# A change to a kernel

A Trainium2 kernel in Tile. Each change is traced through the code before it is run; then its result is given, and at the end why.

## The inputs

From the reference program:

~~~python
kernel_name = 'mk_adaln_d1_jaxref_r4_555c22'
~~~

The reference program's inputs, by name, type and shape:

~~~text
L0_attn_x: float32 [4, 512, 512]
L0_attn_Wq: float32 [512, 2048]
L0_attn_bq: float32 [2048]
L0_attn_Wk: float32 [512, 2048]
L0_attn_bk: float32 [2048]
L0_attn_Wv: float32 [512, 2048]
L0_attn_bv: float32 [2048]
L0_attn_Wo: float32 [2048, 512]
L0_attn_bo: float32 [512]
L0_ffn_gate_weight: float32 [8, 512]
L0_ffn_w_gate: float32 [8, 352, 512]
L0_ffn_w_up: float32 [8, 352, 512]
L0_ffn_w_down: float32 [8, 512, 352]
L0_ffn_sw_gate: float32 [704, 512]
L0_ffn_sw_up: float32 [704, 512]
L0_ffn_sw_down: float32 [512, 704]
L0_c: float32 [4, 512]
L0_wmod: float32 [512, 3072]
~~~

## The kernel

This version passes the check below. Parts that the changes do not touch are left out, as marked.

~~~python
from contextlib import ExitStack
import concourse.bass as bass
import concourse.tile as tile
from concourse import mybir
from concourse._compat import with_exitstack
from concourse.masks import make_causal_mask, make_identity
F32 = mybir.dt.float32
AF = mybir.ActivationFunctionType
ALU = mybir.AluOpType
AX = mybir.AxisListType
PSUM = bass.MemoryType.PSUM
P = 128
B, S, D = 4, 512, 512
H, DH = 16, 128
NE, F, NSH = 8, 352, 2
NC = D // P
NTB = S // P
GH = 4
NG = H // GH
HW = S // 2
QT = S // H
FCH = [(0, 128), (128, 128), (256, 96)]
FS = NSH * F
SCH = [(i * P, min(P, FS - i * P)) for i in range(-(-FS // P))]
EW = 2 * NC * F + len(FCH) * D
SW = 2 * NC * FS + len(SCH) * D
EGU = 2 * NC * F
TOPK = 2
CAP = B * S
NT = TOPK * B * S // P + NE - 1
NFILL = 15
NROW = NE * CAP + (NE - 1) * P
I32 = mybir.dt.int32
MASKED = -3.0e38
EPS = 1e-5
SA, CA, GA, SB, CB, GB = range(6)
# ... lines 37 to 55 left out
):
    nc = tc.nc
    qscale = DH**-0.5
    ENG = mybir.EngineType
    const = ctx.enter_context(tc.tile_pool(name="const", bufs=1))
    psum = ctx.enter_context(tc.tile_pool(name="psum", bufs=2, space=PSUM))
    small = ctx.enter_context(tc.tile_pool(name="small", bufs=4))
    work = ctx.enter_context(tc.tile_pool(name="work", bufs=2))
    banks = ExitStack()
    attention = True
    psum2 = banks.enter_context(tc.tile_pool(name="psum2", bufs=1, space=PSUM))
    def bank(tag, name):
        if tag in ("ps", "pt"):
            return psum.tile([P, 512], F32, tag=tag, name=name)
        bufs = {"w": 3, "po": 1}.get(tag) if attention else 2
        return psum2.tile([P, 512], F32, tag=tag, bufs=bufs, name=name)
    ident = const.tile([P, P], F32, name="ident")
    make_identity(nc, ident)
    cmask = const.tile([P, P], F32, name="cmask")
    make_causal_mask(nc, cmask, mask_val=MASKED)
    ones = const.tile([P, P], F32, name="ones")
    nc.gpsimd.memset(ones, 1.0)
    before = const.tile([P, P], F32, name="before")
    nc.gpsimd.affine_select(
        out=before,
        in_=ones,
        compare_op=ALU.is_gt,
        fill=0.0,
        base=0,
        pattern=[[1, P]],
        channel_multiplier=-1,
    )
    rank = const.tile([P, NE], F32, name="rank")
    slot0 = const.tile([P, NE], F32, name="slot0")
    full = const.tile([P, B * NTB], F32, name="full")
    ltri = const.tile([P, NE, NE], F32, name="ltri")
    tileno = const.tile([P, NT], F32, name="tileno")
# ... lines 93 to 101 left out
    nothing = const.tile([P, P], F32, name="nothing")
    nc.gpsimd.memset(nothing, 0.0)
    dram = ctx.enter_context(tc.tile_pool(name="dram", bufs=1, space=bass.MemoryType.DRAM))
    xs = dram.tile([NROW, D], F32, name="xs")
    ys = dram.tile([NT * P, D], F32, name="ys")
    cT = const.tile([P, NC, B], F32, name="cT")
    nc.sync.dma_start(out=cT, in_=cond)
    bqT = const.tile([P, H], F32, name="bqT")
    bkT = const.tile([P, H], F32, name="bkT")
    bvT = const.tile([P, H], F32, name="bvT")
    gwT = const.tile([P, NC, NE], F32, name="gwT")
    mod = const.tile([P, 2, NC, B], F32, name="mod")
    hots = [const.tile([P, B * NTB, NE], F32, name=f"hots_{k}") for k in range(TOPK)]
    cw = [const.tile([P, B * NTB], F32, name=f"cw_{k}") for k in range(TOPK)]
    slots = [const.tile([P, B * NTB], I32, name=f"slots_{k}") for k in range(TOPK)]
    at = const.tile([P, B * NTB, NE], F32, name="at")
    seen = const.tile([P, B * NTB + 1, NE], F32, name="seen")
    nc.gpsimd.memset(seen[:, 0, :], 0.0)
    xr = dram.tile([B - 1, P, NTB * D], F32, name="xr")
    h2 = dram.tile([B, P, NC * S], F32, name="h2")
    xres = {}
    mod_rows = dram.tile([6, B, D], F32, name="mod_rows")
    cs = small.tile([P, NC, B], F32, tag="cs", bufs=1, name="cs")
    nc.scalar.activation(cs, cT, AF.Silu)
    def load_wmod(pool, tag, sec):
        wm = pool.tile([P, NC, D], F32, tag=tag, bufs=2 if tag == "kT" else 1, name=f"wm_{sec}")
        nc.sync.dma_start(
            out=wm,
            in_=wmod[:, sec * D : (sec + 1) * D].rearrange("(c p) n -> p c n", p=P),
        )
        return wm
    def modulate(sec, wm):
        pm = bank("ps", f"pm_{sec}")[:B, :]
        for c in range(NC):
            nc.tensor.matmul(
                pm, lhsT=cs[:, c, :], rhs=wm[:, c, :], start=(c == 0), stop=(c == NC - 1)
            )
        row = work.tile([B, D], F32, tag="gy", name=f"row_{sec}")
        if sec in (CA, CB):
            nc.vector.tensor_scalar_add(row, pm, 1.0)
        elif sec in (SA, SB):
            nc.vector.tensor_copy(row, pm)
        else:
            sgn = work.tile([B, D], F32, tag="gy", name=f"sgn_{sec}")
            nc.vector.tensor_scalar(sgn, pm, 0.0, 2.0, op0=ALU.is_ge, op1=ALU.mult)
            nc.vector.tensor_scalar_mul(row, pm, -1.0)
            nc.vector.tensor_max(row, row, pm)
            nc.vector.tensor_scalar_max(row, row, 0.25)
            nc.vector.tensor_scalar_add(sgn, sgn, -1.0)
            nc.vector.tensor_mul(row, row, sgn)
        if sec in (SA, CA):
            pt = bank("pt", f"pmt_{sec}")
            for c in range(NC):
                nc.tensor.transpose(
                    pt[:, c * B : (c + 1) * B], row[:, c * P : (c + 1) * P], ident[:B, :B]
                )
            nc.vector.tensor_copy(
                mod[:, sec].rearrange("p c b -> p (c b)"), pt[:, : NC * B]
            )
        else:
            nc.sync.dma_start(out=mod_rows[sec], in_=row)
    def spread(dst, sec, b=None):
        if b is None:
            src = mod_rows[sec].unsqueeze(0).to_broadcast([P, B, D])
        else:
            src = mod_rows[sec, b : b + 1, :].to_broadcast([P, D])
        nc.sync.dma_start(out=dst, in_=src)
    right = ExitStack()
    left = ExitStack()
    h2s = {}
    def normed(b, n):
        if n == 1:
            src = xh = late["first"]
        else:
            src = xres[b]
            xh = work.tile([P, NTB, D], F32, tag="xh", bufs=1, name=f"xh_{n}_{b}")
            rows = [
                work.tile([P, D], F32, tag=f"rows{k}", bufs=1, name=f"rows{k}_{b}")
                for k in range(2)
            ]
            spread(rows[0], CB, b)
            spread(rows[1], SB, b)
        mv = small.tile([P, NTB, 2], F32, tag="mv", name=f"mv_{n}_{b}")
        for t in range(NTB):
            st = small.tile([P, 6], F32, tag="st", name=f"st_{n}_{b}_{t}")
            nc.vector.bn_stats(st, src[:, t, :])
            nc.vector.bn_aggr(mv[:, t, :], st)
            if t == 1:
                yield
        rstd = small.tile([P, NTB], F32, tag="rstd", name=f"rstd_{n}_{b}")
        nc.vector.tensor_scalar_add(rstd, mv[:, :, 1], EPS)
        nc.vector.reciprocal(rstd, rstd)
        nc.scalar.activation(rstd, rstd, AF.Sqrt)
        yield
        for t in range(NTB):
            nc.vector.tensor_scalar(
                xh[:, t, :],
                src[:, t, :],
                mv[:, t, 0:1],
                rstd[:, t : t + 1],
                op0=ALU.subtract,
                op1=ALU.mult,
            )
            if n == 2:
                nc.vector.tensor_mul(xh[:, t, :], xh[:, t, :], rows[0])
                nc.gpsimd.tensor_add(xh[:, t, :], xh[:, t, :], rows[1])
            if t == 1:
                yield
        late[b] = xh
    def turned_block(b, n, xh, c):
        pt = bank("pt", f"pln_{n}_{b}_{c}")
        for t in range(NTB):
            nc.tensor.transpose(
                pt[:, t * P : (t + 1) * P], xh[:, t, c * P : (c + 1) * P], ident
            )
        return pt
    def turn(b, c, xh, dst):
        pt = turned_block(b, 1, xh, c)
        kh, c2 = divmod(c, 2)
        dst = dst[:, 2 * kh : 2 * kh + 2, c2, :]
        pt = pt.rearrange("p (s w) -> p s w", s=2)
        scale, shift = mod[:, CA, c, b : b + 1], mod[:, SA, c, b : b + 1]
        if c2 == 0:
            nc.scalar.activation(dst, pt, AF.Identity, bias=shift, scale=scale)
        else:
            nc.vector.tensor_scalar(
                dst, pt, scale, shift, op0=ALU.mult, op1=ALU.add
            )
    def bc(a):
        return a.unsqueeze(2).to_broadcast([P, NTB, NE])
    def route(b, xh):
        def t8(tag):
            return small.tile([P, NTB, NE], F32, tag=tag, bufs=2, name=f"{tag}_{b}")
        def t1(tag):
            return small.tile([P, NTB], F32, tag=tag, bufs=2, name=f"{tag}_{b}")
        sc, red = t8("sc"), t1("red")
        hTs = {}
        def logits(c):
            pl = bank("w" if attention else "po", f"prt_{b}_{c}")[:, : NTB * NE]
            for t in range(NTB):
                nc.tensor.matmul(
# ... lines 243 to 249 left out
            if c == 0:
                nc.vector.tensor_copy(sc, pl)
            else:
                nc.vector.tensor_add(sc, sc, pl)
        for c in range(NC):
            pt = turned_block(b, 2, xh, c)
            if b + 1 < B:
                hTs[c] = work.tile([P, S], F32, tag="gy", name=f"hT_{b}_{c}")
            else:
                hTs[c] = h2s[b][:, c, :]
            nc.scalar.copy(hTs[c], pt)
            if b + 1 < B:
                nc.sync.dma_start(out=h2[b, :, c * S : (c + 1) * S], in_=hTs[c])
            if c > 0:
                logits(c - 1)
            yield
        logits(NC - 1)
        nc.vector.tensor_reduce(red, sc, AX.X, ALU.max)
        nc.vector.tensor_tensor(sc, sc, bc(red), ALU.subtract)
        nc.scalar.activation(sc, sc, AF.Exp)
        nc.vector.tensor_reduce(red, sc, AX.X, ALU.add)
        nc.vector.reciprocal(red, red)
        nc.vector.tensor_tensor(sc, sc, bc(red), ALU.mult)
        blks = slice(b * NTB, (b + 1) * NTB)
        def top(k):
            best, first = t1(f"m{k}"), t1(f"f{k}")
            hot = hots[k][:, blks, :]
            nc.vector.tensor_reduce(best, sc, AX.X, ALU.max)
            nc.vector.tensor_tensor(hot, sc, bc(best), ALU.is_equal)
            nc.vector.tensor_tensor(
                hot, hot, rank.unsqueeze(1).to_broadcast([P, NTB, NE]), ALU.mult
            )
            nc.vector.tensor_reduce(first, hot, AX.X, ALU.max)
            nc.vector.tensor_tensor(hot, hot, bc(first), ALU.is_equal)
            return best, hot
        m1, hot1 = top(0)
        nc.vector.scalar_tensor_tensor(
            sc, hot1, -2.0, sc, op0=ALU.mult, op1=ALU.add
        )
        m2, hot2 = top(1)
        den = t1("den")
        nc.vector.tensor_add(den, m1, m2)
        nc.vector.tensor_scalar_add(den, den, 1e-20)
# ... lines 293 to 295 left out
        yield
        hit = t8("hit")
        nc.vector.tensor_add(hit, hot1, hot2)
        for t in range(NTB):
            k = b * NTB + t
            nc.vector.tensor_add(seen[:, k + 1, :], seen[:, k, :], hit[:, t, :])
        pr = bank("pt", f"prk_{b}")[:, : NTB * NE]
        nc.tensor.matmul(
            pr, lhsT=before, rhs=hit.rearrange("p t e -> p (t e)"), start=True, stop=False
        )
        nc.tensor.matmul(
            pr,
            lhsT=ones,
# ... lines 309 to 312 left out
        nc.vector.tensor_tensor(
            at[:, blks, :],
            pr.rearrange("p (t e) -> p t e", e=NE),
            slot0.unsqueeze(1).to_broadcast([P, NTB, NE]),
            ALU.add,
        )
        for k, hot in ((0, hot1), (1, hot2)):
            mine, slot = t8("mine"), t1("slot")
            nc.vector.tensor_mul(mine, hot, at[:, blks, :])
            nc.vector.tensor_reduce(slot, mine, AX.X, ALU.add)
            nc.vector.tensor_copy(slots[k][:, blks], slot)
            for t in range(NTB):
                sent = nc.gpsimd.indirect_dma_start(
# ... lines 326 to 328 left out
                    ),
                    in_=xh[:, t, :],
                    in_offset=None,
                )
# ... lines 333 to 335 left out
    def plan_tiles(shp):
        def t(tag, *dims, dt=F32):
            return shp.tile([P, *dims], dt, tag=tag, name=tag)
        def over(a, n):
            return a.unsqueeze(1).to_broadcast([P, n, a.shape[1]])
        def each(a, n):
            return a.unsqueeze(2).to_broadcast([P, a.shape[1], n])
        pn = bank("pt", "pn")[:, :NE]
        nc.tensor.matmul(pn, lhsT=ones, rhs=seen[:, B * NTB, :], start=True, stop=True)
        count = t("count", NE)
        nc.vector.tensor_copy(count, pn)
        begun = t("begun", NE, B * NTB)
        nc.vector.tensor_tensor(
            begun, each(count, B * NTB), over(full, NE), ALU.is_gt
        )
        tiles = t("tiles", NE)
        nc.vector.tensor_reduce(tiles, begun, AX.X, ALU.add)
        upto = t("upto", NE, NE)
        nc.vector.tensor_tensor(upto, ltri, over(tiles, NE), ALU.mult)
        ends = t("ends", NE)
        nc.vector.tensor_reduce(ends, upto, AX.X, ALU.add)
        past = t("past", NT, NE)
        nc.vector.tensor_tensor(past, each(tileno, NE), over(ends, NT), ALU.is_ge)
        which = t("which", NT)
        nc.vector.tensor_reduce(which, past, AX.X, ALU.add)
        nc.vector.tensor_scalar_min(which, which, float(NE - 1))
        expert_of = t("expert_of", NT, dt=I32)
        nc.vector.tensor_copy(expert_of, which)
        step = t("step", NE)
        nc.vector.tensor_scalar(
            step, tiles, float(-P), float(CAP), op0=ALU.mult, op1=ALU.add
        )
        nc.vector.tensor_tensor(past, past, over(step, NT), ALU.mult)
        nc.vector.tensor_reduce(which, past, AX.X, ALU.add)
        nc.vector.scalar_tensor_tensor(
            which, tileno, float(P), which, op0=ALU.mult, op1=ALU.add
        )
        row_of = t("row_of", NT, dt=I32)
        nc.vector.tensor_copy(row_of, which)
        move = t("move", NE)
        nc.vector.tensor_sub(move, ends, tiles)
        nc.vector.scalar_tensor_tensor(
            move, move, float(P), slot0, op0=ALU.mult, op1=ALU.subtract
        )
        nc.vector.tensor_add(at, at, over(move, B * NTB))
        rows = []
        for k in range(TOPK):
            mine, row, found = t("mine", B * NTB, NE), t("row", B * NTB), t(f"rows{k}", B * NTB, dt=I32)
            nc.vector.tensor_mul(mine, hots[k], at)
            nc.vector.tensor_reduce(row, mine, AX.X, ALU.add)
            nc.vector.tensor_copy(found, row)
            rows.append(found)
        return expert_of, row_of, rows
    PROD = [(0, 0), (1, 2), (6, 3), (3, 6), (4, 1), (5, 5), (2, 4)]
    def sums_of_a(eng, w):
        eng.tensor_add(w[:, 4], w[:, 2], w[:, 3])
        eng.tensor_sub(w[:, 2], w[:, 0], w[:, 2])
        eng.tensor_sub(w[:, 5], w[:, 4], w[:, 0])
        eng.tensor_sub(w[:, 6], w[:, 1], w[:, 5])
    def sums_of_b(eng, w):
        eng.tensor_sub(w[:, 4], w[:, 3], w[:, 1])
        eng.tensor_sub(w[:, 1], w[:, 1], w[:, 0])
        eng.tensor_sub(w[:, 5], w[:, 3], w[:, 1])
        eng.tensor_sub(w[:, 6], w[:, 5], w[:, 2])
    att = left.enter_context(tc.tile_pool(name="att", bufs=2))
    wts = right.enter_context(tc.tile_pool(name="wts", bufs=2, side="right"))
    def seven(name, n, mm, take):
        def product(k):
            w = bank("w", f"w{k}_{name}")[:, :n]
            mm(k - 1, w)
            return w
        def tmp(k):
            return att.tile(
                [P, n], F32, tag=f"{k}_{n}", bufs=1, name=f"{k}_{name}"
            )
        p1, u2, u3 = (tmp(k) for k in ("p1", "u2", "u3"))
        p5 = tmp("p5") if "p5" in take else None
        take["p1"](p1, product(1))
        yield
        take["11"](product(2), p1)
        yield
        take["u2"](u2, product(6), p1)
        yield
        take["u3"](u3, product(7), u2)
        yield
        w5 = product(5)
        if "p5" in take:
            take["p5"](p5, w5)
        take["22"](p5 if "p5" in take else w5, u3)
        u4 = None
        if "u4" in take:
            u4 = tmp("u4")
            take["u4"](u4, p5 if "p5" in take else w5, u2)
        yield
        take["21"](product(4), u3)
        yield
        take["12"](product(3), *((p5, u2) if u4 is None else (u4,)))
    sbk = const.tile([P, H], F32, name="sbk")
    dbk = const.tile([P, H // 2], F32, name="dbk")
    dbq = const.tile([P, H // 2], F32, name="dbq")
    def load_wq(j):
        w = wts.tile([P, 7, 2, DH], F32, tag="wq", name="wq")
        nc.sync.dma_start(out=w[:, :4].rearrange("p q c n -> p (q c n)"), in_=wq[j])
        sums_of_a(nc.gpsimd, w)
        return w
    def load_wk(i):
        w = wts.tile([P, 7, 2, DH], F32, tag="wk", name="wk")
        nc.sync.dma_start(out=w[:, :4].rearrange("p q c n -> p (q c n)"), in_=wk[i])
        sums_of_a(nc.gpsimd, w)
        return w
    def load_wv(g):
        w = wts.tile([P, 7, 2, 2 * DH], F32, tag="wv", bufs=1, name="wv")
        nc.sync.dma_start(out=w[:, :4].rearrange("p q c n -> p (q c n)"), in_=wv[g])
        sums_of_a(nc.gpsimd, w)
        return w
    def load_wo(b, g):
        w = att.tile([P, 2, 7, HW], F32, tag="wo", bufs=1, name=f"wo_{b}_{g}")
        nc.sync.dma_start(
            out=w[:, :, :4, :].rearrange("p h q n -> p h (q n)"),
            in_=wo[g].rearrange("p (h q) -> p h q", h=2),
        )
        nc.gpsimd.tensor_mul(
            w[:, :, :4, :].rearrange("p h (k s) n -> p h k (s n)", k=2),
            w[:, :, :4, :].rearrange("p h (k s) n -> p h k (s n)", k=2),
            ga_bc[b].unsqueeze(1).unsqueeze(1).to_broadcast([P, 2, 2, D]),
        )
        sums_of_b(nc.gpsimd, w.rearrange("p h q n -> p q h n"))
        return w
    def project_q(b, j, w, qT):
        def mm(i, dst):
            sa, sb_ = PROD[i]
            for c in range(2):
                nc.tensor.matmul(
                    dst,
                    lhsT=w[:, sa, c, :],
                    rhs=h7[b][:, sb_, c, :],
                    start=c == 0,
                    stop=c == 1,
                )
        tokens = qT.rearrange("p (t j) -> p t j", j=H)
        def out(r, s):
            return tokens[:, s * HW : (s + 1) * HW, j + r * (H // 2)]
        bias, d = bqT[:, j : j + 1], dbq[:, j : j + 1]
        yield from seven(
            f"q_{b}_{j}",
            HW,
            mm,
            {
                "p1": lambda o, p: nc.scalar.activation(o, p, AF.Identity, bias=bias),
                "u2": lambda o, p, u: nc.vector.tensor_add(o, p, u),
                "u3": lambda o, p, u: nc.vector.scalar_tensor_tensor(
                    o, p, d, u, op0=ALU.add, op1=ALU.add
                ),
                "22": lambda p, u3: nc.vector.tensor_add(out(1, 1), p, u3),
                "u4": lambda o, p, u2: nc.vector.tensor_add(o, p, u2),
                "21": lambda p, u3: nc.vector.tensor_sub(out(1, 0), u3, p),
                "11": lambda p, p1: nc.vector.tensor_add(out(0, 0), p, p1),
                "12": lambda p, u4: nc.vector.tensor_add(out(0, 1), p, u4),
            },
        )
    def project_k(b, g, ws2, kT):
        def mm(k, dst):
            sa, sb_ = PROD[k]
            for q in range(2):
                for c in range(2):
                    nc.tensor.matmul(
                        dst[:, q * HW : (q + 1) * HW],
                        lhsT=ws2[q][:, sa, c, :],
                        rhs=h7[b][:, sb_, c, :],
                        start=q == 0 and c == 0,
                        stop=q == 1 and c == 1,
                    )
        def out(r, s):
            return kT[:, :, r, s * HW : (s + 1) * HW]
        def by_pair(a):
            return a.rearrange("p (q n) -> p q n", q=2)
        def biased(o, p, biases, scale):
            for q in range(2):
                nc.scalar.activation(
                    o[:, q], p[:, q], AF.Identity, bias=biases[q], scale=scale
                )
        def add(o, p, u, scale=qscale):
            nc.vector.scalar_tensor_tensor(
                o, by_pair(p), scale, by_pair(u), op0=ALU.mult, op1=ALU.add
            )
# ... lines 521 to 523 left out
        def u3(o, p, u):
            biased(by_pair(o), by_pair(p), d, qscale)
            nc.gpsimd.tensor_add(o, o, u)
# ... lines 527 to 539 left out
                "u4": lambda o, p5, u2: nc.gpsimd.tensor_add(o, p5, u2),
# ... lines 541 to 544 left out
    def halves(a):
        return a.rearrange("p (t n) -> p t n", t=2)
    def project_v(b, g, w, v):
        def mm(k, dst):
            sa, sb_ = PROD[k]
            for t2 in range(2):
                for c in range(2):
                    nc.tensor.matmul(
                        dst[:, t2 * HW : (t2 + 1) * HW],
                        lhsT=h7[b][:, sb_, c, t2 * P : (t2 + 1) * P],
                        rhs=w[:, sa, c, :],
                        start=t2 == 0 and c == 0,
                        stop=t2 == 1 and c == 1,
                    )
        def out(r, s):
            return v[:, 2 * s : 2 * s + 2, r * HW : (r + 1) * HW]
# ... lines 561 to 573 left out
                "u4": lambda o, p5, u2: nc.gpsimd.tensor_add(o, p5, u2),
# ... lines 575 to 578 left out
    def project_out(b, g, oSs, w):
        def mm(k, dst):
            sa, sb_ = PROD[k]
            for t2 in range(2):
                for hp in range(2):
                    nc.tensor.matmul(
                        dst[:, t2 * HW : (t2 + 1) * HW],
                        lhsT=oSs[hp][:, sa, t2 * P : (t2 + 1) * P],
                        rhs=w[:, hp, sb_, :],
                        start=t2 == 0 and hp == 0,
                        stop=t2 == 1 and hp == 1,
                    )
        def into(r, s):
            return xres[b][:, 2 * r : 2 * r + 2, s * HW : (s + 1) * HW]
        def add(eng, r, s, *terms):
            for t in terms:
                eng.tensor_add(into(r, s), into(r, s), halves(t))
        def last(p, p5, u2):
            add(nc.vector, 0, 1, p)
            add(nc.gpsimd, 0, 1, p5, u2)
        def less(p, u3):
            nc.vector.tensor_sub(into(1, 0), into(1, 0), halves(p))
            add(nc.gpsimd, 1, 0, u3)
        def first(p, p1):
            add(nc.vector, 0, 0, p)
            add(nc.gpsimd, 0, 0, p1)
        yield from seven(
# ... lines 606 to 608 left out
            {
                "p1": lambda o, p: nc.scalar.copy(o, p),
                "u2": lambda o, p, u: nc.vector.tensor_add(o, p, u),
                "u3": lambda o, p, u: nc.vector.tensor_add(o, p, u),
# ... lines 613 to 619 left out
    QO = [i * (i + 1) // 2 * P for i in range(NTB)]
    KO = [0, 512, 896, 1152]
    def scores(name, u, h, qT, kT, prob):
        rsum = small.tile([P, NTB], F32, tag="rsum", name=f"rsum_{name}")
        for i in range(NTB):
# ... lines 625 to 635 left out
            nmax = small.tile([P, 1], F32, tag="nmax", name=f"nmax_{name}_{i}")
# ... lines 637 to 641 left out
            if i + 1 == NTB:
                nc.vector.reciprocal(rsum, rsum)
                for k in range(NTB):
                    blk = prob[:, QO[k] : QO[k] + (k + 1) * P]
                    nc.scalar.mul(blk, blk, rsum[:, k : k + 1])
            else:
                yield
    def attend(name, u, h, prob, v, oS):
        probT = att.tile([P, 10 * P], F32, tag="probT", bufs=1, name=f"probT_{name}")
        for js in ((0,), (1,), (2, 3)):
            pt = bank("pt", f"ppt_{name}_{js[0]}")
            at = 0
            for j in js:
                for i in range(j, NTB):
                    nc.tensor.transpose(
                        pt[:, at : at + P],
                        prob[:, QO[i] + j * P : QO[i] + (j + 1) * P],
                        ident,
                    )
                    at += P
            dst = probT[:, KO[js[0]] : KO[js[0]] + at]
            if js[0] != 1:
                nc.vector.tensor_copy(dst, pt[:, :at])
            else:
                nc.scalar.copy(dst, pt[:, :at])
            yield
        po = bank("po", f"po_{name}")
        for j in range(NTB):
            nc.tensor.matmul(
                po[:, j * P :],
                lhsT=v()[:, j, u * DH : (u + 1) * DH],
                rhs=probT[:, KO[j] : KO[j] + (NTB - j) * P],
                start=(j == 0),
                stop=(j == NTB - 1),
            )
        nc.scalar.activation(
            oS[:, u % 2 : 4 : 2, :],
            po.rearrange("p (s n) -> p s n", s=2),
            AF.Identity,
            bias=bvT[:, h : h + 1],
        )
        if u % 2 == 1:
            sums_of_a(nc.gpsimd, oS)
    h7, ga_bc, late = {}, {}, {}
    def load_first(b):
        late["first"] = work.tile([P, NTB, D], F32, tag="xh", bufs=1, name=f"xh_1_{b}")
        nc.sync.dma_start(
            out=late["first"], in_=x[b].rearrange("(t p) d -> p t d", p=P)
        )
    def load_x(b):
        xres[b] = work.tile([P, NTB, D], F32, tag="xres", bufs=1, name=f"xres_{b}")
        nc.sync.dma_start(out=xres[b], in_=x[b].rearrange("(t p) d -> p t d", p=P))
    load_first(0)
    wm = load_wmod(att, "v", SA)
    wm2 = load_wmod(att, "kT", CA)
    for dst, src in ((bqT, bq), (bkT, bk), (bvT, bv), (gwT, router)):
        nc.sync.dma_start(out=dst, in_=src)
    wk_t = [load_wk(0), load_wk(1)]
    wq_t = [load_wq(0), load_wq(1)]
    wv_t = [load_wv(0)]
    nc.vector.tensor_scalar_mul(sbk, bkT, qscale)
    nc.vector.tensor_sub(dbk, sbk[:, 1:H:2], sbk[:, 0:H:2])
    nc.vector.tensor_sub(dbq, bqT[:, H // 2 :], bqT[:, : H // 2])
    bo_bc = const.tile([P, D], F32, name="bo_bc")
    def quadrants(b):
        h7[b] = att.tile([P, 7, 2, HW], F32, tag="h7", bufs=1, name=f"h7_{b}")
        for c in range(NC):
            turn(b, c, late["first"], h7[b])
            if c == NC - 1:
                sums_of_b(nc.vector, h7[b])
            else:
                yield
    def with_bias(b):
        ga_bc[b] = att.tile([P, D], F32, tag="ga_bc", bufs=1, name=f"ga_bc_{b}")
        spread(ga_bc[b], GA, b)
        gbo = work.tile([P, D], F32, tag="gy", name=f"gbo_{b}")
        nc.gpsimd.tensor_mul(gbo, bo_bc, ga_bc[b])
        for t in range(NTB):
            nc.gpsimd.tensor_add(xres[b][:, t, :], xres[b][:, t, :], gbo)
    NGB = B * NG
    kTs, vs, oSs, wos, qTs = {}, {}, {}, {}, {}
    def next_k(G):
        b, g = divmod(G, NG)
        kTs[G] = att.tile([P, 2, 2, S], F32, tag="kT", name=f"kT_{b}_{g}")
        yield from project_k(b, g, [wk_t.pop(0), wk_t.pop(0)], kTs[G])
        if G + 1 < NGB:
            wk_t.extend(load_wk(2 * ((g + 1) % NG) + q) for q in range(2))
    def next_q(b, j):
        if j == 0:
            qTs[b] = att.tile([P, H * S], F32, tag="qT", bufs=1, name=f"qT_{b}")
        yield from project_q(b, j, wq_t.pop(0), qTs[b])
        if j + 2 < H // 2 or b + 1 < B:
            wq_t.append(load_wq((j + 2) % (H // 2)))
    def queries(b):
        return in_order(*(next_q(b, j) for j in range(H // 2)))
    def next_v(G):
        b, g = divmod(G, NG)
        vs[G] = att.tile([P, NTB, GH * DH], F32, tag="v", bufs=1, name=f"v_{G}")
        yield from project_v(b, g, wv_t.pop(0), vs[G])
        if G + 1 < NGB:
            wv_t.append(load_wv((g + 1) % NG))
    def next_o(G):
        yield from project_out(*divmod(G, NG), oSs.pop(G), wos.pop(G))
        if (G + 1) % NG:
            wos[G + 1] = load_wo(*divmod(G + 1, NG))
    def first_half(G, u, prob):
        b, g = divmod(G, NG)
        yield from scores(f"{G}_{u}", u, g * GH + u, qTs[b], kTs[G], prob)
    def second_half(G, u, prob):
        if u % 2 == 0:
            oSs.setdefault(G, []).append(
                att.tile([P, 7, HW], F32, tag="oS", name=f"oS_{G}_{u}")
            )
        h = G % NG * GH + u
        yield from attend(f"{G}_{u}", u, h, prob, lambda: vs[G], oSs[G][-1])
    def second_norm(b):
        yield from normed(b, 2)
        nc.sync.dma_start(out=xr[b], in_=xres[b].rearrange("p t d -> p (t d)"))
        yield
        yield from route(b, late[b])
    def by_turns(*gens):
        gens = list(gens)
        while gens:
            for gen in list(gens):
                if next(gen, gens) is gens:
                    gens.remove(gen)
                yield
    def in_order(*gens):
        for gen in gens:
            while next(gen, gens) is not gens:
                yield
            yield
    def steps(gen, n):
        for k in range(n):
            next(gen)
            if k + 1 < n:
                yield
    def weave(main, n, fill, count):
        done = 0
        for k in range(n):
            next(main, None)
            while done * n < count * (k + 1):
                done += 1
                next(fill, None)
    def drain(gen):
        for _ in gen:
            pass
    SEVEN = 7
    with tc.manual_schedule(engines={ENG.PE, ENG.SP}):
        modulate(SA, wm)
        modulate(CA, wm2)
        drain(normed(0, 1))
        drain(quadrants(0))
        drain(next_k(0))
        weave(queries(0), 8 * SEVEN, next_v(0), SEVEN)
        mods = [GA, SB, CB, GB]
        wm = load_wmod(work, "xh", mods[0])
        pending = None
        fill = iter(())
        for G in range(NGB):
            b, g = divmod(G, NG)
            for u in range(GH):
                prob = att.tile([P, 10 * P], F32, tag="prob", name=f"prob_{G}_{u}")
                parts = [first_half(G, u, prob)]
                if pending is not None:
                    parts.append(second_half(*pending))
                pending = (G, u, prob)
                count = 0
                if u == 0:
                    fill = next_k(G + 1) if g == 0 else iter(())
                    count = 2
                elif u == 1 and g > 0:
                    fill = in_order(next_v(G), next_o(G - 1))
                    count = 2 * SEVEN
                elif u == 2 and g == 3 and b + 1 < B:
                    fill = in_order(quadrants(b + 1), next_k(G + 1))
                    count = NC
                elif u == 2 and 0 < g < 3:
                    fill = next_k(G + 1)
                    count = 3
                    if g == 2 and b + 1 < B:
                        fill = by_turns(fill, normed(b + 1, 1))
                        count = 5
                else:
                    count = 4 if g < 3 else SEVEN
                if g == 0 and b > 0:
                    if u == 0:
                        late["second"] = second_norm(b - 1)
                        fill = by_turns(fill, steps(late["second"], 9))
                    count = (4, 4, 5, 3)[u]
                main = by_turns(*parts)
                next(parts[0])
                weave(main, 4 * len(parts), fill, count)
                if u == 3 or (u == 1 and g > 0):
                    drain(fill)
                    fill = iter(())
                if b > 0 and (g, u) == (1, 0):
                    drain(late["second"])
                if g == 3 and u == 3 and b + 1 < B:
                    long = in_order(second_half(*pending), next_o(G), next_v(G + 1))
                    weave(queries(b + 1), 8 * SEVEN, long, 4 + 2 * SEVEN)
                    pending = None
                if mods:
                    modulate(mods[0], wm)
                    if mods.pop(0) == GA:
                        load_x(0)
                        nc.sync.dma_start(out=bo_bc, in_=bo.to_broadcast([P, D]))
                        with_bias(0)
                        wos[0] = load_wo(0, 0)
                    if mods:
                        wm = load_wmod(work, "xh", mods[0])
                if b + 1 < B:
                    if (g, u) == (1, 2):
                        load_first(b + 1)
                if b > 0 and (g, u) == (0, 3):
                    load_x(b)
                    with_bias(b)
                    wos[G] = load_wo(b, 0)
                k, n = GH * G + u - 1, NROW // P // NFILL
                if 0 <= k < NFILL:
                    nc.sync.dma_start(
                        out=xs[k * n * P : (k + 1) * n * P, :].rearrange(
                            "(p n) (c w) -> p (n c) w", p=P, w=P
                        ),
                        in_=nothing.unsqueeze(1).to_broadcast([P, n * NC, P]),
                    )
            if G == NGB - 1:
                right.close()
        shp = right.enter_context(tc.tile_pool(name="shared", bufs=1, side="right"))
        ws = shp.tile([P, 2 * NC * FS], F32, name="ws")
        nc.sync.dma_start(out=ws, in_=wshr[:, : 2 * NC * FS])
        drain(second_half(*pending))
        drain(next_o(NGB - 1))
    left.close()
    banks.close()
    moe = left.enter_context(tc.tile_pool(name="moe", bufs=2, reuse_waits="tile"))
    attention = False
    psum2 = banks.enter_context(tc.tile_pool(name="psum3", bufs=2, space=PSUM))
    gb_bc = moe.tile([P, B, D], F32, tag="gb_bc", bufs=1, name="gb_bc")
    sgu = ws.rearrange("p (w c f) -> p w c f", w=2, c=NC)
    sdn = moe.tile([P, len(SCH), D], F32, tag="sdn", bufs=1, name="sdn")
    def shared_hidden(b, k):
# ... lines 884 to 895 left out
        sg = moe.tile([P, S], F32, tag="sg", name=f"sg_{b}_{k}")
        nc.scalar.activation(sg[:fn, :], pg[:fn, :], AF.Silu)
        hid = moe.tile([P, S], F32, tag="hid", bufs=len(SCH) + 1, name=f"hid_{b}_{k}")
        nc.vector.tensor_mul(hid[:fn, :], sg[:fn, :], pu[:fn, :])
        return hid
    def shared_down(b, hids):
        for t in range(NTB):
# ... lines 903 to 912 left out
            sy = work.tile([P, D], F32, tag="gy", name=f"sy_{bt}")
# ... lines 914 to 917 left out
    wgu = [moe.tile([P, EGU], F32, tag=f"wgu{j}", bufs=1, name=f"wgu{j}") for j in range(2)]
    wdn = [moe.tile([P, EW - EGU], F32, tag=f"wdn{j}", bufs=1, name=f"wdn{j}") for j in range(2)]
    expert = {}
    def other(i):
        if i < 2:
            return {}
        return dict(
            cond=expert[i] != expert[i - 2]
        )
    def load_in(i):
        expert[i] = e = nc.sync.value_load(
            expert_of[0:1, i : i + 1], min_val=0, max_val=NE - 1
        )
        nc.sync.dma_start(
            out=wgu[i % 2],
            in_=wexp[bass.ds(e, 1), :, :EGU].rearrange("o p w -> p (o w)"),
            **other(i),
        )
    def load_rows(i):
        r = nc.sync.value_load(row_of[0:1, i : i + 1], min_val=0, max_val=NROW - P)
        xt = moe.tile([P, D], F32, tag="xt", bufs=3, name=f"xt_{i}")
        nc.sync.dma_start(out=xt, in_=xs[bass.ds(r, P), :])
        return xt
    def load_down(i):
        e = expert[i]
        nc.sync.dma_start(
            out=wdn[i % 2],
            in_=wexp[bass.ds(e, 1), :, EGU:].rearrange("o p w -> p (o w)"),
            **other(i),
        )
    def tile_in(i, xt):
        pt = bank("pt", f"pxt_{i}")
        for c in range(NC):
            nc.tensor.transpose(
                pt[:, c * P : (c + 1) * P], xt[:, c * P : (c + 1) * P], ident
            )
        xT = moe.tile([P, NC, P], F32, tag="xT", name=f"xT_{i}")
        nc.vector.tensor_copy(xT.rearrange("p c s -> p (c s)"), pt)
        return xT
    def tile_hidden(i, xT):
# ... lines 958 to 969 left out
        sg = moe.tile([P, F], F32, tag="tsg", name=f"tsg_{i}")
        nc.scalar.activation(sg, pg[:, :F], AF.Silu)
        ht = moe.tile([P, F], F32, tag="ht", name=f"ht_{i}")
        nc.vector.tensor_mul(ht, sg, pu[:, :F])
        return ht
    def tile_turn(i, ht):
        pt = bank("pt", f"pht_{i}")
        for k, (f0, fn) in enumerate(FCH):
            nc.tensor.transpose(pt[:fn, k * P : (k + 1) * P], ht[:, f0 : f0 + fn], ident)
        hT_t = moe.tile([P, len(FCH), P], F32, tag="hTt", name=f"hTt_{i}")
        nc.vector.tensor_copy(
            hT_t[:, 0:2, :].rearrange("p k s -> p (k s)"), pt[:, : 2 * P]
        )
        nc.scalar.copy(hT_t[:96, 2, :], pt[:96, 2 * P : 3 * P])
        return hT_t
    def tile_down(i, hT_t):
        py = bank("po", f"pyt_{i}")
        for k, (_, fn) in enumerate(FCH):
# ... lines 988 to 994 left out
        yt = moe.tile([P, D], F32, tag="yt", name=f"yt_{i}")
        nc.scalar.copy(yt, py)
        return yt
    def keep(i, yt):
        nc.sync.dma_start(out=ys[i * P : (i + 1) * P, :], in_=yt)
    half = B // 2
    def finish(bt):
        b, t = divmod(bt, NTB)
        nc.sync.dma_start(out=out[b, t * P : (t + 1) * P, :], in_=xres[b][:, t, :])
    y_sb = []
    def fetch(n, bt):
        if not y_sb:
            y_sb.append(work.tile([P, 2, TOPK, D], F32, tag="xh", bufs=1, name="y_sb"))
        y = y_sb[0][:, n % 2]
        for k in range(TOPK):
            nc.gpsimd.indirect_dma_start(
                out=y[:, k, :],
                out_offset=None,
                in_=ys,
                in_offset=bass.IndirectOffsetOnAxis(ap=rows[k][:, bt : bt + 1], axis=0),
            )
    def combine(n, bt):
        b, t = divmod(bt, NTB)
        y1, y2 = (y_sb[0][:, n % 2, k, :] for k in range(TOPK))
        nc.vector.tensor_scalar_mul(y1, y1, cw[0][:, bt : bt + 1])
        nc.vector.scalar_tensor_tensor(
            y2, y2, cw[1][:, bt : bt + 1], y1, op0=ALU.mult, op1=ALU.add
        )
        nc.vector.tensor_mul(y2, y2, gb_bc[:, b, :])
        nc.gpsimd.tensor_add(xres[b][:, t, :], xres[b][:, t, :], y2)
        if b < half:
            finish(bt)
    with tc.manual_schedule(engines={ENG.PE, ENG.DVE, ENG.Activation, ENG.SP}):
        def load_h2(b):
            h2s[b] = moe.tile([P, NC, S], F32, tag="h2", bufs=2, name=f"h2s_{b}")
            nc.sync.dma_start(out=h2s[b].rearrange("p c s -> p (c s)"), in_=h2[b])
        load_h2(0)
        nc.sync.dma_start(
            out=sdn.rearrange("p k d -> p (k d)"), in_=wshr[:, 2 * NC * FS :]
        )
        spread(gb_bc, GB)
        load_h2(1)
        for b in range(B - 1):
            xres[b] = moe.tile([P, NTB, D], F32, tag=f"xr{b}", bufs=1, name=f"xr_{b}")
            nc.sync.dma_start(out=xres[b].rearrange("p t d -> p (t d)"), in_=xr[b])
        steps = [(b, k) for b in range(B) for k in range(len(SCH))]
        first, rest = steps[: len(steps) // 2], steps[len(steps) // 2 :]
        hids = {b: [] for b in range(B)}
        def shared(b, k):
            hids[b].append(shared_hidden(b, k))
            if k == 0 and b % half > 0:
                shared_down(b - 1, hids.pop(b - 1))
        for n, step in enumerate(first):
            shared(*step)
            if n == 0:
                for _ in normed(B - 1, 2):
                    pass
                xh = late[B - 1]
            elif n == 2:
                h2s[B - 1] = moe.tile([P, NC, S], F32, tag="h2b", bufs=1, name="h2s_last")
                routing = route(B - 1, xh)
                next(routing)
            elif 2 < n < 7:
                next(routing)
            elif n == 7:
                next(routing)
                expert_of, row_of, rows = plan_tiles(shp)
                load_h2(2)
            elif n == 8:
                load_in(0)
                load_in(1)
                load_down(0)
                load_down(1)
            elif n == 10:
                xts = {0: load_rows(0), 1: load_rows(1)}
        shared_down(half - 1, hids.pop(half - 1))
        turned = {0: tile_in(0, xts.pop(0))}
        flat, made = {}, {}
        for i in range(NT + 1):
            if i < NT:
                ht = tile_hidden(i, turned.pop(i))
                if i + 2 < NT:
                    load_in(i + 2)
                    xts[i + 2] = load_rows(i + 2)
                if i + 1 < NT:
                    turned[i + 1] = tile_in(i + 1, xts.pop(i + 1))
            if i >= 1:
                yt = tile_down(i - 1, flat.pop(i - 1))
                if i + 1 < NT:
                    load_down(i + 1)
# ... lines 1085 to 1088 left out
        for n, step in enumerate(rest):
            if n == 0:
                fetch(0, order[0])
                fetch(1, order[1])
            elif n <= len(order) // 2:
                for m in (2 * n - 2, 2 * n - 1):
                    combine(m, order[m])
                    if m + 2 < len(order):
                        fetch(m + 2, order[m + 2])
            shared(*step)
        shared_down(B - 1, hids.pop(B - 1))
    banks.close()
    left.close()
    right.close()
def kernel(**inputs):
# ... lines 1104 to 1107 left out
    def per_head(v):
        return v.reshape(H, DH).T
    def by_chunk(w):
        e, k, n = w.shape
        c = -(-k // P)
        full = np.zeros((e, c * P, n), w.dtype)
        full[:, :k] = w
        return full.reshape(e, c, P, n).transpose(0, 2, 1, 3).reshape(e, P, c * n)
    def chunked(w):
        return w.T.reshape(NC, P, w.shape[0]).transpose(1, 0, 2)
    def by_quadrant(w, r):
        n = w.shape[-1]
        w = w.reshape(2, 2, P, 2, r, n)
        return w.transpose(4, 2, 3, 0, 1, 5).reshape(r, P, 8 * n)
# ... lines 1122 to 1124 left out
    given = {
# ... lines 1126 to 1132 left out
        ),
        "wo": wo_h.reshape(NG, 2, 2, DH, 2, HW)
        .transpose(0, 3, 1, 2, 4, 5)
        .reshape(NG, P, 8 * HW),
        "bq": per_head(a["attn_bq"]),
        "bk": per_head(a["attn_bk"]),
        "bv": per_head(a["attn_bv"]),
        "bo": a["attn_bo"].reshape(1, D),
        "cond": chunked(a["c"]),
        "wmod": a["wmod"],
# ... lines 1143 to 1162 left out
    for name, v in given.items():
        v = np.ascontiguousarray(v)
        arrays[f"in_{name}_dram"] = v
        args.append(
            nc.dram_tensor(
# ... lines 1168 to 1170 left out
    args.append(nc.dram_tensor("out_0_dram", (B, S, D), F32, kind="ExternalOutput").ap())
# ... lines 1172 to 1176 left out
~~~

## The check

Each version is built for the chip and then run in the instruction-level simulator with its race detector on. The run must end, and the outputs must be finite and agree with the reference within bounds. A version can fail by a data race, a semaphore race, a deadlock, NaN or inf, wrong values, a read of memory that it has not written, or a refusal by the build. The simulator fills memory that was never written with NaN and refuses most reads of bytes that still belong to an earlier tile. Tile gives a tile its slot at its first write; tiles of one tag take their slots in the order in which the code first writes them, while other ready work may be reordered; a deadlock over slots is found when the kernel is built.

## Change 1, to the kernel above

~~~diff
--- before.py
+++ after.py
@@ -175,12 +175,7 @@
         else:
             src = xres[b]
             xh = work.tile([P, NTB, D], F32, tag="xh", bufs=1, name=f"xh_{n}_{b}")
-            rows = [
-                work.tile([P, D], F32, tag=f"rows{k}", bufs=1, name=f"rows{k}_{b}")
-                for k in range(2)
-            ]
-            spread(rows[0], CB, b)
-            spread(rows[1], SB, b)
+            rows = late["mod"]
         mv = small.tile([P, NTB, 2], F32, tag="mv", name=f"mv_{n}_{b}")
         for t in range(NTB):
             st = small.tile([P, 6], F32, tag="st", name=f"st_{n}_{b}_{t}")
@@ -208,6 +203,13 @@
             if t == 1:
                 yield
         late[b] = xh
+    def load_rows_of(b):
+        late["mod"] = [
+            work.tile([P, D], F32, tag=f"rows{k}", bufs=1, name=f"rows{k}_{b}")
+            for k in range(2)
+        ]
+        spread(late["mod"][0], CB, b)
+        spread(late["mod"][1], SB, b)
     def turned_block(b, n, xh, c):
         pt = bank("pt", f"pln_{n}_{b}_{c}")
         for t in range(NTB):
@@ -270,6 +272,7 @@
         nc.vector.tensor_reduce(red, sc, AX.X, ALU.add)
         nc.vector.reciprocal(red, red)
         nc.vector.tensor_tensor(sc, sc, bc(red), ALU.mult)
+        yield
         blks = slice(b * NTB, (b + 1) * NTB)
         def top(k):
             best, first = t1(f"m{k}"), t1(f"f{k}")
@@ -283,6 +286,7 @@
             nc.vector.tensor_tensor(hot, hot, bc(first), ALU.is_equal)
             return best, hot
         m1, hot1 = top(0)
+        yield
         nc.vector.scalar_tensor_tensor(
             sc, hot1, -2.0, sc, op0=ALU.mult, op1=ALU.add
         )
@@ -299,6 +303,7 @@
         for t in range(NTB):
             k = b * NTB + t
             nc.vector.tensor_add(seen[:, k + 1, :], seen[:, k, :], hit[:, t, :])
+        yield
         pr = bank("pt", f"prk_{b}")[:, : NTB * NE]
         nc.tensor.matmul(
             pr, lhsT=before, rhs=hit.rearrange("p t e -> p (t e)"), start=True, stop=False
@@ -316,6 +321,7 @@
             slot0.unsqueeze(1).to_broadcast([P, NTB, NE]),
             ALU.add,
         )
+        yield
         for k, hot in ((0, hot1), (1, hot2)):
             mine, slot = t8("mine"), t1("slot")
             nc.vector.tensor_mul(mine, hot, at[:, blks, :])
@@ -424,7 +430,7 @@
         take["22"](p5 if "p5" in take else w5, u3)
         u4 = None
         if "u4" in take:
-            u4 = tmp("u4")
+            u4 = tmp("p1")
             take["u4"](u4, p5 if "p5" in take else w5, u2)
         yield
         take["21"](product(4), u3)
@@ -702,7 +708,6 @@
     nc.vector.tensor_scalar_mul(sbk, bkT, qscale)
     nc.vector.tensor_sub(dbk, sbk[:, 1:H:2], sbk[:, 0:H:2])
     nc.vector.tensor_sub(dbq, bqT[:, H // 2 :], bqT[:, : H // 2])
-    bo_bc = const.tile([P, D], F32, name="bo_bc")
     def quadrants(b):
         h7[b] = att.tile([P, 7, 2, HW], F32, tag="h7", bufs=1, name=f"h7_{b}")
         for c in range(NC):
@@ -711,11 +716,13 @@
                 sums_of_b(nc.vector, h7[b])
             else:
                 yield
-    def with_bias(b):
+    def load_ga(b):
         ga_bc[b] = att.tile([P, D], F32, tag="ga_bc", bufs=1, name=f"ga_bc_{b}")
         spread(ga_bc[b], GA, b)
+    def with_bias(b):
         gbo = work.tile([P, D], F32, tag="gy", name=f"gbo_{b}")
-        nc.gpsimd.tensor_mul(gbo, bo_bc, ga_bc[b])
+        nc.sync.dma_start(out=gbo, in_=bo.to_broadcast([P, D]))
+        nc.gpsimd.tensor_mul(gbo, gbo, ga_bc[b])
         for t in range(NTB):
             nc.gpsimd.tensor_add(xres[b][:, t, :], xres[b][:, t, :], gbo)
     NGB = B * NG
@@ -750,7 +757,7 @@
     def second_half(G, u, prob):
         if u % 2 == 0:
             oSs.setdefault(G, []).append(
-                att.tile([P, 7, HW], F32, tag="oS", name=f"oS_{G}_{u}")
+                att.tile([P, 7, HW], F32, tag="oS", bufs=3, name=f"oS_{G}_{u}")
             )
         h = G % NG * GH + u
         yield from attend(f"{G}_{u}", u, h, prob, lambda: vs[G], oSs[G][-1])
@@ -766,6 +773,10 @@
                 if next(gen, gens) is gens:
                     gens.remove(gen)
                 yield
+    def steps_of(gen, n):
+        for _ in range(n):
+            next(gen)
+            yield
     def in_order(*gens):
         for gen in gens:
             while next(gen, gens) is not gens:
@@ -787,15 +798,29 @@
         for _ in gen:
             pass
     SEVEN = 7
+    def rest_of_modulation():
+        mods = [GA, SB, CB, GB]
+        wm = load_wmod(work, "xh", mods[0])
+        while mods:
+            yield
+            modulate(mods[0], wm)
+            if mods.pop(0) == GA:
+                load_x(0)
+                load_ga(0)
+                with_bias(0)
+                wos[0] = load_wo(0, 0)
+            if mods:
+                wm = load_wmod(work, "xh", mods[0])
+            yield
     with tc.manual_schedule(engines={ENG.PE, ENG.SP}):
         modulate(SA, wm)
         modulate(CA, wm2)
         drain(normed(0, 1))
         drain(quadrants(0))
         drain(next_k(0))
-        weave(queries(0), 8 * SEVEN, next_v(0), SEVEN)
-        mods = [GA, SB, CB, GB]
-        wm = load_wmod(work, "xh", mods[0])
+        fill = by_turns(next_v(0), rest_of_modulation())
+        weave(queries(0), 8 * SEVEN, fill, 2 * SEVEN + 1)
+        drain(fill)
         pending = None
         fill = iter(())
         for G in range(NGB):
@@ -806,57 +831,55 @@
                 if pending is not None:
                     parts.append(second_half(*pending))
                 pending = (G, u, prob)
-                count = 0
                 if u == 0:
-                    fill = next_k(G + 1) if g == 0 else iter(())
-                    count = 2
-                elif u == 1 and g > 0:
-                    fill = in_order(next_v(G), next_o(G - 1))
-                    count = 2 * SEVEN
-                elif u == 2 and g == 3 and b + 1 < B:
-                    fill = in_order(quadrants(b + 1), next_k(G + 1))
-                    count = NC
-                elif u == 2 and 0 < g < 3:
-                    fill = next_k(G + 1)
-                    count = 3
-                    if g == 2 and b + 1 < B:
-                        fill = by_turns(fill, normed(b + 1, 1))
-                        count = 5
+                    if g == 0 and b > 0:
+                        fill, count = next_o(G - 1), SEVEN
+                    elif g == 0:
+                        fill, count = next_k(G + 1), 2
+                    elif g == 1 and b > 0:
+                        fill, count = by_turns(next_k(G + 1), late["second"]), 2 * SEVEN
+                    elif g < 3:
+                        fill, count = next_k(G + 1), SEVEN
+                    else:
+                        fill, count = iter(()), 0
+                elif g == 0:
+                    if u == 1 and b > 0:
+                        late["second"] = second_norm(b - 1)
+                        fill = by_turns(next_k(G + 1), steps(late["second"], SEVEN))
+                    count = 5 if b > 0 else (0, 2, 2, 1)[u]
+                elif u == 1:
+                    fill, count = next_v(G), 9
+                elif u == 2:
+                    fill, count = next_o(G - 1), 5
+                    if g == 3 and b + 1 < B:
+                        fill, count = by_turns(fill, quadrants(b + 1)), SEVEN + NC
+                    elif g == 2 and b + 1 < B:
+                        fill, count = by_turns(fill, normed(b + 1, 1)), SEVEN
+                elif g == 3 and b + 1 < B:
+                    fill, count = next_k(G + 1), SEVEN
                 else:
-                    count = 4 if g < 3 else SEVEN
-                if g == 0 and b > 0:
-                    if u == 0:
-                        late["second"] = second_norm(b - 1)
-                        fill = by_turns(fill, steps(late["second"], 9))
-                    count = (4, 4, 5, 3)[u]
+                    count = 4
                 main = by_turns(*parts)
                 next(parts[0])
                 weave(main, 4 * len(parts), fill, count)
-                if u == 3 or (u == 1 and g > 0):
+                if u == 3 or g * u > 0 and u < 2 or u == 0 and G > 0 or g == 3:
                     drain(fill)
                     fill = iter(())
-                if b > 0 and (g, u) == (1, 0):
-                    drain(late["second"])
                 if g == 3 and u == 3 and b + 1 < B:
-                    long = in_order(second_half(*pending), next_o(G), next_v(G + 1))
-                    weave(queries(b + 1), 8 * SEVEN, long, 4 + 2 * SEVEN)
+                    long = in_order(second_half(*pending), next_v(G + 1))
+                    weave(queries(b + 1), 8 * SEVEN, long, 4 + SEVEN)
                     pending = None
-                if mods:
-                    modulate(mods[0], wm)
-                    if mods.pop(0) == GA:
-                        load_x(0)
-                        nc.sync.dma_start(out=bo_bc, in_=bo.to_broadcast([P, D]))
-                        with_bias(0)
-                        wos[0] = load_wo(0, 0)
-                    if mods:
-                        wm = load_wmod(work, "xh", mods[0])
                 if b + 1 < B:
-                    if (g, u) == (1, 2):
+                    if (g, u) == (2, 0):
                         load_first(b + 1)
+                if b > 0 and (g, u) == (0, 1):
+                    load_ga(b)
+                    wos[G] = load_wo(b, 0)
                 if b > 0 and (g, u) == (0, 3):
                     load_x(b)
                     with_bias(b)
-                    wos[G] = load_wo(b, 0)
+                if (g, u) == (3, 0):
+                    load_rows_of(b)
                 k, n = GH * G + u - 1, NROW // P // NFILL
                 if 0 <= k < NFILL:
                     nc.sync.dma_start(
@@ -1055,9 +1078,9 @@
                 routing = route(B - 1, xh)
                 next(routing)
             elif 2 < n < 7:
-                next(routing)
+                drain(steps_of(routing, (1, 1, 1, 4)[n - 3]))
             elif n == 7:
-                next(routing)
+                drain(routing)
                 expert_of, row_of, rows = plan_tiles(shp)
                 load_h2(2)
             elif n == 8:
~~~

### Trace

**1. The hunks.**
- `normed`: takes `rows = late["mod"]`. The two `rows{k}` tiles (tags unchanged, bufs=1) move to `load_rows_of`.
- `route`: four new `yield`s.
- `seven`: `u4` uses tag `p1_{n}`; tags `u4_256` and `u4_512` go.
- `bo_bc` goes from `const`. `with_bias` splits into `load_ga` and `with_bias`, with `bo` loaded into `gbo` (tag `gy`).
- `oS`: bufs 2 to 3.
- `steps_of` and `rest_of_modulation` are new. The GA, SB, CB, GB sections move beside `queries(0)`.
- The fill table in the G/u loop is rewritten. `next_o`, `load_first`, `load_ga`, `load_wo` and the row loads move.
- Last section: routing is advanced by 1, 1, 1, 4, then drained.

**2. rows.** `load_rows_of(b)` runs after (3,0) of batch b. `normed(b-1, 2)` starts at (0,1) of batch b, so it finds the rows of b-1. For b=3 the final `normed(B - 1, 2)` finds rows loaded at (3,0) of b=3. Both `mod_rows` sections are written in `rest_of_modulation`, drained before G=0. The earlier rows tile is last read in batch b's g=0, before the next write at (3,0). Every read has its writer.

**3. route.** The `next` calls are: four for c=0..3, 5 softmax, 6 `top(0)`, 7 `top(1)` and `den`, 8 `hit` and `seen`, 9 `pr` and `at`, 10 the sends. The last section spends one at n=2, three at n=3..5, and four (5 to 8) at n=6; `drain` takes the rest. `steps_of` cannot meet an early end. Is `steps` safe, being rebound to a list later? The loop calls the function before that line, and the last section uses `steps_of`. `pr` is written and read between two yields, so no bank is held over one.

**4. p1 shared with u4.** p1 is read by `take["11"]` and `take["u2"]`, the second and third steps. u4 is first written at the fifth, and `take["12"]` gets `(u4,)`. Could two `seven`s of one n interleave? `queries` has n=256 and its companion `next_v` 512. Each fill holds at most one of `next_k`, `next_v`, `next_o`, and is drained before another replaces it. Part of `project_k` and `project_v` is left out, but their callbacks receive p1 only through those two calls. The repeated tile name matches `name="wq"`, also given to many tiles. No read of p1 follows u4's write.

**5. Initial modulation.** `load_wmod(work, "xh", ...)` takes the slot of `xh_1_0`, whose transposes came in `drain(quadrants(0))`. Each later `wm` follows the matmuls of its predecessor. For GA, `sgn` and `row` hold both `gy` slots. `gbo`'s DMA waits for one, freed by `nc.vector.tensor_mul(row, row, sgn)` or the `mod_rows` DMA, both earlier. SP is kept in code order, and no earlier SP item needs a later one. `load_ga(0)` precedes `with_bias(0)` and `load_wo(0, 0)`. `gbo` is filled by DMA before the in-place SBUF multiply on GpSimd, which is legal. This hunk is ordered.

**6. gy at (0,3), b > 0.** `steps(late["second"], SEVEN)` makes seven calls: four finish `normed` and the `xr` DMA, three run c=0..2. `drain(fill)` precedes `load_x(b)`, so every read of `xres[b-1]` is issued. `hTs[2]` is still owed to `logits(2)` and holds one slot; `gbo` takes the one left by `hTs[1]`. `hTs[3]` then takes `gbo`'s after the GpSimd adds. Two slots suffice.

**7. k and v sequence.** `next_k(1)` runs at (0,0) for b=0. For b>0 the g=0 call is at (0,1). The others are at (1,0), (2,0) and (3,3): one per G. `kTs[G+1]` takes the slot of `kTs[G-1]`, whose scores are finished. `next_v(G)` runs at (g,1) with count 9 over n=8: two calls at k=0, one each after, seven by k=5. `attend(G,0)` reaches its `po` matmuls at the seventh `main` step, k=6. Therefore v is wholly written in code order before its read. For g=0 and b>0, `long` gives four calls to `second_half` and seven to `next_v`.

**8. oS slots.** `next_o(G-1)` now runs at u=2, so at (g,1) the two tiles of G-1 and `oS_G_0` are live: three slots. The fourth tile, `oS_G_2`, is first written at (g,3), k=6.
- g=1: five calls at u=2, the other two by k=2 of u=3. Released in time.
- g=3: drained at u=2.
- g=2, b<3: `by_turns` with `normed(b+1, 1)` gives `next_o` four calls and `normed` three at u=2. At u=3 the four calls are normed's end, o5, o6, o7, at k=0, 2, 4, 6. So o7 comes just after the activation that first writes `oS_2_2`. Is that a cycle?

**9. The g=2 case followed.** PE order is the `po` matmuls, then o7's matmuls, which read the old oS. Those need a `w` bank, freed by earlier work, and not the waiting ScalarE activation. ScalarE is not in `engines={ENG.PE, ENG.SP}`. o7 issues, the old slots free, and the activation proceeds; the next `po` comes later. No cycle.

**10. wo, ga_bc, xres, h7, xh.** At (0,0), b>0, `next_o(G-1)` is drained because `u == 0 and G > 0`, so the `wo` slot is free for `load_wo(b, 0)` at (0,1), after `load_ga(b)`. `second_norm(b-1)` starts after those adds to `xres`. `late["second"]` is drained at (1,0), `load_first(b+1)` follows at (2,0), and `quadrants(b+1)` at (3,2) comes after `next_v(G)`, `next_k(G)` and the queries of b. All slots of these bufs=1 tags are released earlier in code.

**11. Space in bytes.** `const` about 6080, `small` about 1920, `work` 4096+8192+4096+8192 = 24576. `att`: kT 16384, v 8192, h7 14336, ga_bc 2048, qT 32768, wo 14336, prob 10240, probT 5120, oS 21504, temporaries 3072+8192, together 136192. `wts` 43008. Total 211776, against the roughly 208 KiB (212992) that the Trainium skill's SBUF page gives as usable. Growth is 7168-3072-2048 = 2048, and about 1.2 KB remains; tiles on omitted lines could narrow it. PSUM stays at 2+2+3+1 = 8 banks.

**12. Weighing.** No printed line yields a fault. The riskiest new access is the write of `oS_G_2` at g=2 ahead of o7, closed by PE reaching o7 without that activation. The residual risk is the narrow SBUF margin. The forecast is a pass.

Verdict before the run: it passes the check (chance of passing: 80 in 100).

### Result

The version passed the check. It also gave the right result on a Trainium2 chip.

## Why change 1 passed

A near version deadlocked:

~~~text
DeadlockException: Deadlock detected!
Tile wv_1264 (needed by I-1265, InstDMACopy from kernel.py::454) is waiting for a slot of tag 'wv' (without tag= or offset=, a tile's tag is its name) of pool 'wts' (bufs=1); all of that tag's slots are held by wv_748.
Tile u2_v_0_1_1197 (needed by I-1225, InstTensorTensor from kernel.py::573) is waiting for a slot of tag 'u2_512' of pool 'att' (bufs=1); all of that tag's slots are held by u2_k_0_2_1114.
Tile w3_v_0_1_1258 (needed by I-1259, InstMatmult from kernel.py::558) is waiting for a slot of tag 'w' of pool 'psum2' (bufs=3); all of that tag's slots are held by w4_v_0_1_1247, w6_v_0_1_1220, w7_v_0_1_1226.
[cut]
~~~

From that version to this one (the hunks that bear on the fault; 7 others are left out):

~~~diff
--- before.py
+++ after.py
@@ -829,40 +832,36 @@
                     parts.append(second_half(*pending))
                 pending = (G, u, prob)
-                if u == 0 and g == 0 and b > 0:
-                    fill, count = next_o(G - 1), SEVEN
-                elif u == 0 and g == 0:
-                    fill, count = next_k(G + 1), 2
-                elif u == 1 and g == 0 and b > 0:
-                    late["second"] = second_norm(b - 1)
-                    fill = by_turns(next_k(G + 1), steps(late["second"], SEVEN))
-                    count = 5
+                if u == 0:
+                    if g == 0 and b > 0:
+                        fill, count = next_o(G - 1), SEVEN
+                    elif g == 0:
+                        fill, count = next_k(G + 1), 2
+                    elif g == 1 and b > 0:
+                        fill, count = by_turns(next_k(G + 1), late["second"]), 2 * SEVEN
+                    elif g < 3:
+                        fill, count = next_k(G + 1), SEVEN
+                    else:
+                        fill, count = iter(()), 0
                 elif g == 0:
-                    count = (0, 2, 2, 2)[u] if b == 0 else 5
-                elif u == 0:
-                    if g == 1 and b > 0:
-                        fill, count = late["second"], SEVEN
-                    elif g < 3:
-                        keys = next_k(G + 1)
-                        fill, count = steps(keys, 3), 3
+                    if u == 1 and b > 0:
+                        late["second"] = second_norm(b - 1)
+                        fill = by_turns(next_k(G + 1), steps(late["second"], SEVEN))
+                    count = 5 if b > 0 else (0, 2, 2, 1)[u]
                 elif u == 1:
-                    fill, count = in_order(next_v(G), next_o(G - 1)), 2 * SEVEN
-                elif g < 3:
-                    if u == 2:
-                        if g == 1 and b > 0:
-                            keys = next_k(G + 1)
-                        fill = keys
-                        if g == 2 and b + 1 < B:
-                            fill = by_turns(fill, normed(b + 1, 1))
+                    fill, count = next_v(G), 9
+                elif u == 2:
+                    fill, count = next_o(G - 1), 5
+                    if g == 3 and b + 1 < B:
+                        fill, count = by_turns(fill, quadrants(b + 1)), SEVEN + NC
+                    elif g == 2 and b + 1 < B:
+                        fill, count = by_turns(fill, normed(b + 1, 1)), SEVEN
+                elif g == 3 and b + 1 < B:
+                    fill, count = next_k(G + 1), SEVEN
+                else:
                     count = 4
-                elif b + 1 == B:
-                    count = 0
-                elif u == 2:
-                    fill, count = in_order(quadrants(b + 1), next_k(G + 1)), NC
-                else:
-                    count = SEVEN
                 main = by_turns(*parts)
                 next(parts[0])
                 weave(main, 4 * len(parts), fill, count)
-                if u == 3 or (g == 0 and u == 0 and b > 0) or (g > 0 and u < 2):
+                if u == 3 or g * u > 0 and u < 2 or u == 0 and G > 0 or g == 3:
                     drain(fill)
                     fill = iter(())
~~~

The place most open to breakage is two `seven` generators of width 512 overlapping: `u2_512` has bufs=1, and PE runs in code order.

In the near version, `keys = next_k(G + 1)` and `steps(keys, 3)` at u = 0 stop after three calls. `u2_k_0_2` is then written, but `take["u3"]` and `take["u4"]` must still read it. Draining `fill` there drains only `steps`, not `keys`. At u = 1 `next_v(G)` starts, and its `u2` write needs that slot. The rest of `keys` comes at u = 2, behind the v matmuls on PE.

The message shows this: `u2_v_0_1_1197` waits for `u2_k_0_2_1114`; w6, w7 and w4 of v hold the three `w` banks; w3 and the next `wv` load wait behind them.

This version uses `fill, count = next_k(G + 1), SEVEN` (with `late["second"]` beside it at g = 1 for b > 0). The condition `u == 0 and G > 0` drains that generator before u = 1 starts `next_v(G)`. In g = 0 no other `seven` generator of width 512 starts between `next_k(G + 1)` and the drain at u = 3; for b > 0 `next_o(G - 1)` is drained at u = 0, before it. The rule is slot release in code order on a manually scheduled engine; it comes from the code and the message.

The trace in hindsight. Step 4 decided it: "Each fill holds at most one of `next_k`, `next_v`, `next_o`, and is drained before another replaces it". It asked this for p1 and u4; the near run shows the same fact guarding `u2_512`. Step 7's schedule of `next_k` and `next_v` supports it.



The sums of step 11 recount to 211776 and 2048, though tiles on left-out lines are not in them. Steps 3, 4, 6, 8 and 9 touch left-out parts of `route`, `project_k`, `project_v` and `project_out`. The build settles the SBUF margin of step 11 and the slot question of steps 8 and 9; the chip result was also right.

To carry over. When fill generators sharing bufs=1 tags are rescheduled on an in-order engine, check that each one is exhausted, not merely a wrapper that stops it part way, before another that writes the same tags starts.
